# A change to a kernel

A Trainium2 kernel in raw Bass. Each change is traced through the code before it is run; then its result is given, and at the end why.

## The inputs

From the reference program:

~~~python
kernel_name = 'mk_decoder_preln_d2_seqx_r4_8380a1'
~~~

The reference program's inputs, by name, type and shape:

~~~text
x: float32 [64, 128, 256]
ctx_1024: float32 [64, 128, 256]
L0_attn_W_write: float32 [256, 256]
L0_attn_W_read: float32 [256, 256]
L0_attn_W_alpha: float32 [2, 256]
L0_attn_W_beta: float32 [2, 256]
L0_attn_A_log: float32 [2]
L0_attn_dt_bias: float32 [2]
L0_xattn_Wq1: float32 [16, 16]
L0_xattn_bq1: float32 [16]
L0_xattn_Wq2: float32 [16, 16]
L0_xattn_bq2: float32 [16]
L0_xattn_Wk1: float32 [16, 16]
L0_xattn_bk1: float32 [16]
L0_xattn_Wk2: float32 [16, 16]
L0_xattn_bk2: float32 [16]
L0_xattn_Wv1: float32 [16, 16]
L0_xattn_bv1: float32 [16]
L0_xattn_Wv2: float32 [16, 16]
L0_xattn_bv2: float32 [16]
L0_xattn_Wo: float32 [256, 256]
L0_xattn_bo: float32 [256]
L0_ffn_router_w: float32 [4, 256]
L0_ffn_rn_g: float32 [256]
L0_ffn_rn_b: float32 [256]
L0_ffn_w1: float32 [4, 256, 512]
L0_ffn_ln_g: float32 [4, 512]
L0_ffn_ln_b: float32 [4, 512]
L0_ffn_w2: float32 [4, 512, 256]
L0_ffn_on_g: float32 [256]
L0_ffn_on_b: float32 [256]
L1_attn_Wc_down: float32 [256, 128]
L1_attn_Wq_up: float32 [128, 256]
L1_attn_Wkv_up: float32 [128, 32]
L1_attn_Wc_proj: float32 [256, 256]
L1_xattn_wq: float32 [256, 256]
L1_xattn_wk: float32 [256, 256]
L1_xattn_wv: float32 [256, 256]
L1_xattn_wo: float32 [256, 256]
L1_ffn_gate_w: float32 [256, 8]
L1_ffn_w1: float32 [8, 256, 128]
L1_ffn_b1: float32 [8, 128]
L1_ffn_w2: float32 [8, 128, 256]
L1_ffn_b2: float32 [8, 256]
~~~

## The kernel

This version passes the check below. Parts that the changes do not touch are left out, as marked.

~~~python
from contextlib import ExitStack
import concourse.bass as bass
from concourse import mybir
ALU = mybir.AluOpType
ACT = mybir.ActivationFunctionType
F32 = mybir.dt.float32
I32 = mybir.dt.int32
BF16 = mybir.dt.bfloat16
AX = mybir.AxisListType.X
P = 128
D = 256
C = D // P
G = 4
N = G * P
NH = 16
HD = D // NH
QH = 4
# ... lines 18 to 26 left out
E0, H0 = 4, 512
KC0 = H0 // P
E1, H1 = 8, 128
LEVELS = 7
LN_EPS = 1e-5
# ... lines 32 to 39 stand in the diff
    MT=2, IT=2, V_psum=2, Vb=2, lev0=2, lev=12, inv_eye=2, W_psum=10, W=10, U_psum=10, U=10,
    T_psum=10, T=10, v1_psum=2, v1=2, c_psum=2, c_add=2, vnew_psum=2, vnew=2, oT_psum=2, oT=2, y0_psum=2,
    h_psum=6, h_act=6, lat_psum=1, lat=1, q_psum=6, q=6, k_psum=5, km=5, v_psum=5, v=6,
# ... lines 43 to 50 stand in the diff
)
def decoder_kernel(nc, a, out):
    NB = a["x"].shape[0]
# ... lines 54 to 57 left out
    with ExitStack() as ctx:
        def sb(name, shape, dt=F32):
            return ctx.enter_context(nc.sbuf_tensor(name, shape, dt))
        def sem(name):
            return ctx.enter_context(nc.semaphore(name))
        ident = sb("ident", [P, P])
# ... lines 64 to 73 left out
        eps_ln = sb("eps_ln", [P, 1])
# ... lines 75 to 90 left out
        rgb = sb("rgb", [P, C, 2, E0])
        rsum = sb("rsum", [P, 2, E0])
        w1_0 = sb("w1_0", [P, E0, C, H0])
# ... lines 94 to 103 left out
        wq = sb("wq", [P, C, D])
# ... lines 105 to 112 left out
        arena = sb("arena", [P, 26 * G * D])
# ... lines 114 to 122 left out
        xres = cut(15, G, D)
        xn = cut(16, G, D)
        xT = cut(17, C, N)
        ctxT = cut(18, C, N)
        stats = sb("stats", [P, G, 6])
        parts = sb("parts", [P, 4, G])
# ... lines 129 to 134 stand in the diff
        ones = arena[:, 10 * G * D:10 * G * D + P]
        rep16 = arena[0:HD, 10 * G * D + P:10 * G * D + 2 * P].rearrange("p (a b) -> p a b", b=HD)
        qw_raw = arena[0:HD, 10 * G * D + 2 * P:10 * G * D + 2 * P + 6 * HD + 6]
# ... lines 138 to 161 left out
        QT = cut(8, C, N)
# ... lines 163 to 165 left out
        Ssb = cut(21, 4, QH, P)
# ... lines 167 to 171 left out
        r_raw = sb("r_raw", [P, G, E1])
        r_lg = sb("r_lg", [P, G, E1])
# ... lines 174 to 179 left out
        rank = sb("rank", [P, G, E1])
# ... lines 181 to 183 left out
        ust = sb("ust", [P, 4, 6])
        uparts = sb("uparts", [P, 4, G])
        umv = sb("umv", [P, 4, 2])
        ulg = sb("ulg", [P, 4])
        urs = sb("urs", [P, 4])
# ... lines 189 to 193 left out
        xn0 = sb("xn0", [P, G, D])
# ... lines 195 to 216 left out
        bank = [ctx.enter_context(nc.psum_tensor(f"bank{n}", [P, 512], F32)) for n in range(8)]
        S = {name: sem(name) for name in PER}
        loaded_x, loaded_c, stored = sem("loaded_x"), sem("loaded_c"), sem("stored")
        w_loaded, set_pool, set_pe, set_dve = (sem(n) for n in ("w_loaded", "set_pool", "set_pe", "set_dve"))
        ref_step, ref_var, ref_seed, x_norm, chain_step, au_ready, decay_step, y_ready, yT_psum, cum_ready, cum_psum, col_ready, cum_stored, loaded_row, first_step, moved_now, moved_next, loaded_r, sum_step = (
            sem(n) for n in ("ref_step", "ref_var", "ref_seed", "x_norm", "chain_step", "au_ready", "decay_step", "y_ready", "yT_psum", "cum_ready", "cum_psum", "col_ready", "cum_stored", "loaded_row", "first_step", "moved_now", "moved_next", "loaded_r", "sum_step"))
        def nth(it, per, n, ahead=0):
            return it * per + (ahead * per + n)
        def at(it, name, n):
            assert n > 0
            return nth(it, PER[name], n)
# ... lines 228 to 356 left out
        def _(pool):
            n_set = [0]
            def link(ins):
                n_set[0] += 1
                ins.then_inc(set_pool, 1)
                pool.wait_ge(set_pool, n_set[0])
# ... lines 363 to 461 left out
            with pool.Fori(0, NIT) as it:
# ... lines 463 to 472 left out
                pool.tensor_tensor(xres[:, :, :], xres[:, :, :], xn0[:, :, :], ALU.add).then_inc(S["xin_used"], 1)
                linked = [0]
                def link(operation, *operands, known=False, behind=0):
                    if linked[0] > behind and not known:
                        pool.wait_ge(chain_step, nth(it, CHAIN_STEPS, linked[0] - behind))
                    operation(*operands).then_inc(chain_step, 1)
                    linked[0] += 1
                src = xn_next[:, :, :]
                pool.wait_ge(moved_next, nth(it, 16, 16))
                chain_products(pool, link, src, 0)
                pool.wait_ge(S["xn"], at(it, "xn", 4))
# ... lines 484 to 490 stand in the diff
                chain_links(pool, link, 1, 0, 8)
                chain_links(pool, link, 1, 8, 16)
                chain_products(pool, link, src, 2)
                chain_links(pool, link, 2, 0, 8)
                chain_links(pool, link, 2, 8, 16)
                pool.wait_ge(S["xT_dve"], at(it, "xT_dve", 4))
                chain_products(pool, link, src, 3)
                assert linked[0] == CHAIN_READ, linked[0]
                chain_links(pool, link, 3, 0, 16)
                chain_end(pool, link)
                assert linked[0] == CHAIN_STEPS, linked[0]
# ... lines 502 to 508 left out
        def _(act):
# ... lines 510 to 512 left out
            def variance_seed(n):
                act.wait_ge(ref_var, n + 1)
                act.activation(row[:, 2, :], row[:, 1, :], ACT.Ln).then_inc(ref_seed, 1)
                act.wait_ge(ref_seed, n * 2 + 1)
                act.activation(row[:, 3, :], row[:, 2, :], ACT.Exp, scale=0.5).then_inc(ref_seed, 1)
            def key_squares(it, a, ready, src):
                act.wait_ge(ready, nth(it, 16, 16))
                for g in range(G):
                    for h in range(DH):
                        n = g * DH + h
                        act.activation(rk[:, n, :], src[:, g, h * P:(h + 1) * P], ACT.Square, accum_out=ssq[:, n:n + 1]).then_inc(S["rk_sq"], 1)
            def key_scale(it, a):
                act.preload_act_table_set(LN_TABLE)
                act.wait_ge(S["rk_max"], nth(it, 1, 1, a))
                act.activation(rnl[:, :], ssq[:, :], ACT.Ln, scale=2.0 ** 40).then_inc(S["rk_log"], 1)
                act.preload_act_table_set(LN_EXP_TABLE)
                act.wait_ge(S["rk_log"], nth(it, 1, 1, a))
                act.activation(rns[:, :], rnl[:, :], ACT.Exp, scale=-0.5, bias=ln_shift[:, 0:1]).then_inc(S["rk_rs"], 1)
            def key_copies(it, a):
                for h in range(DH):
                    act.wait_ge(S["rk_psum"], nth(it, 2, h + 1, a))
                    act.activation(rkT[:, h, :, 1:P + 1], heads(bank[4 + h][:, :]), ACT.Copy).then_inc(S["rkT"], 1)
                for c in range(C):
                    act.wait_ge(S["ax_psum"], nth(it, 2, c + 1, a))
                    act.activation(xT[:, c, :], bank[2 + c][:, :], ACT.Copy).then_inc(S["ax"], 1)
            def beta_exp(it, a):
                act.wait_ge(S["ab_psum"], nth(it, 1, 1, a))
                act.activation(col[:, :, :].rearrange("p g h -> p (g h)"), bank[7][:, 0:G * DH], ACT.Exp, scale=-1.0).then_inc(S["beta_exp"], 1)
            def decay_exp(it, a):
                act.wait_ge(S["dec_mask"], nth(it, 1, 1, a))
                act.activation(dec[:, :, :], dec[:, :, :], ACT.Relu, scale=-1.0).then_inc(S["dec_min"], 1)
                act.wait_ge(S["dec_min"], nth(it, 1, 1, a))
                act.activation(dec[:, :, :], dec[:, :, :], ACT.Exp, scale=-1.0).then_inc(S["dec_exp"], 1)
            for n in range(2):
                variance_seed(n)
            key_squares(0, 0, moved_now, xn0)
            key_scale(0, 0)
            key_copies(0, 0)
# ... lines 551 to 561 stand in the diff
                        act.wait_ge(S["hl_mean"], at(it, "hl_mean", 2 * s + m + 1))
                        act.activation(lnv[:, two], mv[:, two, 1], ACT.Ln, bias=eps_ln[:, 0:1]).then_inc(S["hl_log"], 1)
                        act.wait_ge(S["hl_log"], at(it, "hl_log", 2 * s + m + 1))
# ... lines 565 to 571 stand in the diff
                        for h in range(DH):
                            n = 2 * (l - 1) + h
                            act.wait_ge(S["W_psum"], at(it, "W_psum", n + 1))
                            act.activation(Wm[:, h, :], bank[2 + h][:, :], ACT.Copy).then_inc(S["W"], 1)
                    if l < LEVELS - 2:
                        for h in range(DH):
                            n = 2 * l + h
                            act.wait_ge(S["T_psum"], at(it, "T_psum", n + 1))
                            act.activation(Tm[:, h, :], bank[h][:, :], ACT.Copy).then_inc(S["T"], 1)
                    if l == 0:
                        act.wait_ge(S["ctx_psum"], at(it, "ctx_psum", 1))
                        act.activation(ctxT[:, 0, :], bank[2][:, :], ACT.Copy).then_inc(S["ctxT_act"], 1)
                    if l in (3, 4):
                        act.wait_ge(S["V_psum"], at(it, "V_psum", l - 2))
                        act.activation(Vb[:, 2 * (l - 3):2 * (l - 3) + 2, :].rearrange("p g d -> p (g d)"), bank[6 + l - 3][:, :], ACT.Copy).then_inc(S["Vb"], 1)
                for h in range(DH):
                    act.wait_ge(S["v1_psum"], at(it, "v1_psum", h + 1))
                    act.activation(vnew[:, h, :], bank[6 + h][:, :], ACT.Copy).then_inc(S["v1"], 1)
                variance_seed(it + 2)
                for h in range(DH):
                    act.wait_ge(S["oT_psum"], at(it, "oT_psum", h + 1))
                    act.activation(oT[:, h, :], bank[2 + h][:, :], ACT.Copy).then_inc(S["oT"], 1)
                def attention(a_no):
                    for u in range(QUADS + 8):
# ... lines 596 to 602 stand in the diff
                            if v >= 2:
                                act.wait_ge(S["pv"], at(it, "pv", a_no * QUADS + v - 1))
                            act.activation(PT[:, v % 2], bank[3 + v % 2][:, :].rearrange("p (h q) -> p h q", h=QH), ACT.Copy).then_inc(S["pt"], 1)
                        if u >= 5 and (u - 5) % 4 == 3 and (u - 5) // 4 < G:
                            b = (u - 5) // 4
                            act.wait_ge(S["pv"], at(it, "pv", a_no * QUADS + 4 * b + 4))
                            act.activation(osb[:, b % 2, :], bank[5][:, :], ACT.Copy).then_inc(S["o_sb"], 1)
                        if u >= 7 and (u - 7) % 4 == 3 and (u - 7) // 4 < G:
                            b = (u - 7) // 4
                            act.wait_ge(S["attT_psum"], at(it, "attT_psum", a_no * G + b + 1))
                            act.activation(attT[:, :, b * P:(b + 1) * P],
                                           bank[7][:, 0:C * P].rearrange("p (c t) -> p c t", c=C), ACT.Copy).then_inc(S["attT"], 1)
                def key_masks(a_no, c, src, bias):
                    act.wait_ge(S["k_psum"], at(it, "k_psum", KM_BEFORE[a_no] + c + 1))
# ... lines 617 to 622 left out
                half_rstd(0)
                for n, k in enumerate((1, 2, 0)):
                    if k == 2:
                        xT_copy(1)
                    for c in range(C):
                        act.wait_ge(S["h_psum"], at(it, "h_psum", n * C + c + 1))
                        act.activation(hT[:, k, c, :], bank[(4, 4, 2)[k] + c][:, :], ACT.Tanh, bias=bcol[:, 2 * k:2 * k + 1]).then_inc(S["h_act"], 1)
                for c in range(C):
                    key_masks(0, c, bank[6 + c], True)
                act.preload_act_table_set(LN_EXP_TABLE)
                attention(0)
# ... lines 634 to 645 stand in the diff
                        key_squares(it, 1, moved_next, xn_next)
                    if e == 2:
                        key_scale(it, 1)
                    for k in range(KC0):
                        n = e * KC0 + k
                        act.wait_ge(S["zT_psum"], at(it, "zT_psum", n + 1))
                        act.activation(zT[:, e % 2, k, :], bank[4 + n % 2][:, :], ACT.Relu,
                                       scale=lng[:, e, k:k + 1], bias=lnb[:, e, k:k + 1]).then_inc(S["zT"], 1)
                        if n == 1:
                            gate_exp(0)
                half_rstd(2)
                key_copies(it, 1)
                half_rstd(3)
                beta_exp(it, 1)
                xT_copy(3)
                act.wait_ge(S["lat_psum"], at(it, "lat_psum", 1))
# ... lines 662 to 671 stand in the diff
                gate_exp(1)
                for e in range(E1):
                    act.wait_ge(S["h1_psum"], at(it, "h1_psum", e + 1))
                    act.activation(h1[:, e, :], bank[2 + e % 2][:, :], ACT.Gelu, bias=b1_1[:, e:e + 1]).then_inc(S["h1"], 1)
                    if e == 5:
                        act.wait_ge(S["gT_psum"], at(it, "gT_psum", 1))
                        act.activation(gT[:, :], bank[7][0:E1, :], ACT.Copy).then_inc(S["gT"], 1)
# ... lines 679 to 681 left out
                act.dma_start(out_d[it], xres[:, :, :]).then_inc(stored, 16)
            act.wait_ge(stored, 16 * NIT)
        @block.tensor
        def _(pe):
            mm, tr = pe.matmul, pe.transpose
            pe.wait_ge(w_loaded, 16 * len(loads))
            pe.wait_ge(set_pool, SET_POOL)
            for m in range(2):
                for ce in range(C):
                    for cd in range(C):
                        ins = tr(bank[m][:, cd * D + ce * P:cd * D + ce * P + P], w_nat[:, m, ce, cd * P:(cd + 1) * P], ident[:, :])
            mm(bank[2][:, 0:6 * HD + 6], rep16[:, :, :].rearrange("p a b -> p (a b)"), qw_raw[:, :], start=True, stop=True).then_inc(set_pe, 1)
            pe.wait_ge(set_dve, 1)
# ... lines 695 to 700 stand in the diff
                    mm(bank[scratch][:, :], identb[:, :], causal[:, :, :].rearrange("p h t -> p (h t)"), start=True, stop=True)
            def decay_rows(n, banks):
                pe.wait_ge(y_ready, n + 1)
                keep_busy(1, banks - 1)
                tr(bank[banks][0:SEQS, 0:P], y_nat[:, :], ident[:, :]).then_inc(yT_psum, 1)
            def decay_columns(n, banks):
                pe.wait_ge(cum_ready, n + 1)
                keep_busy(1, banks - 1)
                tr(bank[banks][:, P:P + SEQS], cum_all[:, :], ident[0:SEQS, 0:SEQS]).then_inc(cum_psum, 1)
            def key_features(it, a, src):
# ... lines 711 to 725 left out
            def gram(it, a):
                pe.wait_ge(S["rkT"], nth(it, 2, 2, a))
                for h in range(DH):
                    for g in range(G):
                        ins = mm(bank[4 + h][:, g * P:(g + 1) * P], rkT[:, h, g, 0:P], rkT[:, h, g, 0:P], start=True, stop=True)
                    ins.then_inc(S["G_psum"], 1)
            key_features(0, 0, xn0)
# ... lines 733 to 736 left out
            with pe.Fori(0, NIT) as it:
                def to_features(s):
                    if s == 0:
                        pe.wait_ge(moved_now, nth(it, 16, 16))
# ... lines 741 to 749 stand in the diff
                pe.wait_ge(S["MT"], at(it, "MT", 1))
                to_features(0)
                def context(c):
                    if c == 0:
                        pe.wait_ge(loaded_c, nth(it, 16, 16))
                    for g in range(G):
                        ins = tr(bank[2 + c][:, g * P:(g + 1) * P], ctx_in[:, g, c * P:(c + 1) * P], ident[:, :])
                    ins.then_inc(S["ctx_psum"], 1)
                def read_scores(h):
                    pe.wait_ge(S["xT_dve" if h else "xT_act"], at(it, "xT_act", 1))
# ... lines 760 to 835 left out
                def attention(a_no, masked, chunks, w_out):
                    base = a_no * QUADS
                    for u in range(QUADS + 8):
# ... lines 839 to 860 left out
                        if u >= 4 and u - 4 < QUADS:
# ... lines 862 to 864 left out
                            if v % 4 == 0 and g > 0:
                                pe.wait_ge(S["o_sb"], at(it, "o_sb", a_no * G + g))
# ... lines 867 to 869 left out
                        if u >= 6 and (u - 6) % 4 == 3 and (u - 6) // 4 < G:
                            b = (u - 6) // 4
                            pe.wait_ge(S["o_sb"], at(it, "o_sb", a_no * G + b + 1))
                            if b > 0:
                                pe.wait_ge(S["attT"], at(it, "attT", a_no * G + b))
# ... lines 875 to 882 left out
                def project(a_no, g, w_out):
                    pe.wait_ge(S["attT"], at(it, "attT", a_no * G + g + 1))
# ... lines 885 to 888 left out
                def att_features(a_no, b):
                    pe.wait_ge(S["o_norm"], at(it, "o_norm", a_no * G + b + 1))
# ... lines 891 to 893 left out
                def tanh_layer(k, banks, src):
                    for c in range(C):
                        mm(bank[banks + c][:, :], Wblk[:, 2 * k].rearrange("p a b -> p (a b)"), src[:, c, :], start=True, stop=True).then_inc(S["h_psum"], 1)
                tanh_layer(1, 4, ctxT)
                tanh_layer(2, 2, ctxT)
                pe.wait_ge(S["res"], at(it, "res", 2))
                to_features(1)
                for c in range(C):
                    pe.wait_ge(S["h_act"], at(it, "h_act", c + 1))
                    mm(bank[6 + c][:, :], Wblk[:, 3].rearrange("p a b -> p (a b)"), hT[:, 1, c, :], start=True, stop=True).then_inc(S["k_psum"], 1)
                xT_ready(1)
                tanh_layer(0, 4, xT)
                pe.wait_ge(S["h_act"], at(it, "h_act", 4))
                for g in range(G):
                    for c in range(C):
                        ins = mm(bank[2 + g // 2][:, (g % 2) * D + c * P:(g % 2) * D + (c + 1) * P], hT[:, 2, c, g * P:(g + 1) * P], Wblk[:, 5].rearrange("p a b -> p (a b)"), start=True, stop=True)
                    if g % 2:
                        ins.then_inc(S["v_psum"], 1)
                for c in range(C):
                    pe.wait_ge(S["h_act"], at(it, "h_act", 4 + c + 1))
                    mm(bank[4 + c][:, :], Wblk[:, 1].rearrange("p a b -> p (a b)"), hT[:, 0, c, :], start=True, stop=True).then_inc(S["q_psum"], 1)
# ... lines 915 to 923 stand in the diff
                        pe.wait_ge(S["z"], at(it, "z", 4 * (e - 1) + g + 1))
                    for c in range(C):
                        ins = mm(bank[g][:, :], xT[:, c, g * P:(g + 1) * P], w1_0[:, e, c, :], start=(c == 0), stop=(c == C - 1))
                    ins.then_inc(S["up_psum"], 1)
                for g in range(G):
                    up(0, g)
                for g in range(G):
                    for c in range(C):
                        ins = mm(bank[7][:, g * E0:(g + 1) * E0], xT[:, c, g * P:(g + 1) * P], rgb[:, c, 0, :], start=(c == 0), stop=(c == C - 1))
                ins.then_inc(S["r_psum"], 1)
                keep_busy(8, 4)
                for e in range(E0):
                    for k in range(KC0):
# ... lines 937 to 941 left out
                        for g in range(G):
                            ins = tr(bank[4 + n % 2][:, g * P:(g + 1) * P], z[:, e % 2, g, k * P:(k + 1) * P], ident[:, :])
                        ins.then_inc(S["zT_psum"], 1)
                        if e + 1 < E0:
                            up(e + 1, k)
                    pe.wait_ge(S["zT"], at(it, "zT", KC0 * (e + 1)))
                    for g in range(G):
                        if g % 2 == 0:
# ... lines 950 to 956 stand in the diff
                            ins.then_inc(S["dn_psum"], 1)
                key_features(it, 1, xn_next)
                pe.wait_ge(S["acc"], at(it, "acc", 16))
                beta_columns(it, 1)
                keep_busy(20, 2)
                to_features(3)
                xT_ready(3)
                for c in range(C):
                    ins = mm(bank[2][:, :], Wcd[:, c, :], xT[:, c, :], start=(c == 0), stop=(c == C - 1))
                ins.then_inc(S["lat_psum"], 1)
                pe.wait_ge(S["lat"], at(it, "lat", 1))
                mm(bank[3][:, :], Wkr[:, :, :].rearrange("p a b -> p (a b)"), latT, start=True, stop=True).then_inc(S["k_psum"], 1)
                for c in range(C):
                    mm(bank[4 + c][:, :], Wqu[:, c * P:(c + 1) * P], latT, start=True, stop=True).then_inc(S["q_psum"], 1)
                for g in range(G):
                    ins = mm(bank[2][:, g * HD:(g + 1) * HD], latT[:, g * P:(g + 1) * P], Wkv[:, HD:2 * HD], start=True, stop=True)
# ... lines 973 to 975 left out
                attention(1, True, 1, Wcp)
                for m in range(C):
# ... lines 978 to 990 stand in the diff
                        ins = mm(bank[6 + m][:, :], wq[:, c, m * P:(m + 1) * P], xT[:, c, :], start=(c == 0), stop=(c == C - 1))
                    ins.then_inc(S["q_psum"], 1)
# ... lines 993 to 995 left out
                keep_busy(14, 2)
                to_features(5)
# ... lines 998 to 1002 left out
                for e in range(E1):
# ... lines 1004 to 1008 left out
                    if e == 5:
                        pe.wait_ge(S["g_w"], at(it, "g_w", 2))
# ... lines 1011 to 1035 left out
        def _(dve):
            n_set = [0]
            def link(ins):
                n_set[0] += 1
                ins.then_inc(set_dve, 1)
                dve.wait_ge(set_dve, n_set[0])
# ... lines 1042 to 1044 left out
            link(dve.tensor_tensor(rgb[:, :, 1, :], rwT[:, :, :], rn_b[:, :].unsqueeze(2).broadcast_to([P, C, E0]), ALU.mult))
            link(dve.tensor_scalar(dw[1].bitcast(I32), dw[0].bitcast(I32), HIGH_BITS, None, ALU.bitwise_and))
            link(dve.tensor_tensor(dw[2][:, :, :], dw[0], dw[1], ALU.subtract))
            dve.wait_ge(set_pe, 1)
# ... lines 1049 to 1051 left out
                link(dve.tensor_tensor(Wblk[:, n], bank[2][:, n * HD:(n + 1) * HD].unsqueeze(1).broadcast_to([P, HPC, HD]),
                                       headmask[:, :].unsqueeze(2).broadcast_to([P, HPC, HD]), ALU.mult))
            link(dve.tensor_copy(bcol[:, :], bank[2][:, 6 * HD:6 * HD + 6]))
# ... lines 1055 to 1060 stand in the diff
            r = lambda n: row[:, n, :]
            run = {"n": 0, "at": 0, "before": 0, "ref": 0, "decay": 0, "d": 0}
            def step(ins):
# ... lines 1064 to 1097 left out
            def exact_variance():
# ... lines 1099 to 1101 left out
                ts(r(1), r(1), 1.0 / D, LN_EPS, MUL, ADD).then_inc(ref_var, 1)
# ... lines 1103 to 1300 left out
            decay_column(3)
            with dve.Fori(0, NIT) as it:
# ... lines 1303 to 1318 stand in the diff
                    dve.tensor_tensor(pt[:, 0, :], pt[:, 0, :], pt[:, 2, :], ALU.mult).then_inc(S[name + "_fix"], 1)
# ... lines 1320 to 1331 stand in the diff
                    wait("hl_stats", 4 * s + 2 * m + 2)
                    dve.memset(parts[:, 1, 0:1], 0.0)
                    for g in (2 * m, 2 * m + 1):
                        ins = dve.bn_aggr(mv[:, g, :], stats[:, g, :])
                    ins.then_inc(S["hl_mean"], 1)
                def half_root(s, m):
                    two = slice(2 * m, 2 * m + 2)
                    wait("hl_mean", 2 * s + m + 1)
                    dve.tensor_scalar(parts[:, 2, two], mv[:, two, 1], -0.5, -0.5 * LN_EPS, ALU.mult, ALU.add).then_inc(S["hl_var"], 1)
                    wait("hl_var", 2 * s + m + 1)
                    wait("hl_rstd", 2 * s + m + 1)
                    dve.tensor_tensor(parts[:, 0, two], rstd[:, two], rstd[:, two], ALU.mult).then_inc(S["hl_fix"], 1)
                    wait("hl_fix", 6 * s + 3 * m + 1)
                    dve.tensor_tensor(parts[:, 0, two], parts[:, 0, two], parts[:, 2, two], ALU.mult).then_inc(S["hl_fix"], 1)
                    wait("hl_fix", 6 * s + 3 * m + 2)
                    dve.scalar_tensor_tensor(out=rstd[:, two], in0=parts[:, 0, two], scalar=1.5, in1=rstd[:, two], op0=ALU.add, op1=ALU.mult).then_inc(S["hl_fix"], 1)
                    wait("hl_fix", 6 * s + 3 * m + 3)
                def layer_norm(s, src, add):
                    for m in range(2):
                        if add:
                            add(m)
                        half_stats(s, m, src)
                    for m in range(2):
                        half_root(s, m)
                        for g in (2 * m, 2 * m + 1):
# ... lines 1357 to 1363 stand in the diff
                    dve.tensor_tensor(MT[:, h, :], bank[4 + h][:, :], decb[:, h, :], ALU.mult).then_inc(S["MT"], 1)
                    wait("MT", h + 1)
                    dve.tensor_tensor(heads(Um[:, h, :]), heads(MT[:, h, :]), levmask[:, 0, :].unsqueeze(1).broadcast_to([P, G, P]), ALU.mult).then_inc(S["lev0"], 1)
                    wait("lev0", h + 1)
                    dve.tensor_tensor(heads(Um[:, h, :]), heads(Um[:, h, :]), ident[:, :].unsqueeze(1).broadcast_to([P, G, P]), ALU.add).then_inc(S["inv_eye"], 1)
                xT_copy(0)
# ... lines 1370 to 1397 left out
                def add_y0(m):
                    wait("y0_psum", m + 1)
                    dve.tensor_tensor(xres[:, 2 * m:2 * m + 2, :].rearrange("p g d -> p (g d)"), xres[:, 2 * m:2 * m + 2, :].rearrange("p g d -> p (g d)"), bank[m][:, :], ALU.add).then_inc(S["res"], 1)
                    wait("res", m + 1)
                def attention(a_no):
                    base = a_no * QUADS
                    for u in range(QUADS + 8):
                        if u < QUADS:
# ... lines 1406 to 1411 left out
                            dve.tensor_tensor(Ssb[:, u % 4], sc, smax[:, u, :].unsqueeze(2).broadcast_to([P, QH, P]), ALU.subtract).then_inc(S["s_sub"], 1)
# ... lines 1413 to 1429 left out
                def add_y(a_no, first, m):
                    wait("y_psum", 2 * a_no + m + 1)
                    dve.tensor_tensor(xres[:, 2 * m:2 * m + 2, :].rearrange("p g d -> p (g d)"), xres[:, 2 * m:2 * m + 2, :].rearrange("p g d -> p (g d)"), bank[m][:, :], ALU.add).then_inc(S["res"], 1)
                    wait("res", first + m + 1)
                def v_heads(m, banks, bias):
                    dst = V2[:, 2 * m:2 * m + 2, :, 0:HD].rearrange("p g h d -> p (g h) d")
                    src = bank[banks + m][:, :].rearrange("p (n d) -> p n d", d=HD)
# ... lines 1437 to 1446 left out
                for c in range(C):
                    wait("q_psum", c + 1)
                    dve.tensor_scalar(QT[:, c, :], bank[4 + c][:, :], bcol[:, 1:2], None, ALU.add).then_inc(S["q"], 1)
                attention(0)
                wait("bias_res", 1)
                def gates(n, E):
                    wait_rank = lambda name: wait(name, n + 1)
                    dve.tensor_reduce(gmx[:, :], r_raw[:, :, 0:E], AX, ALU.max).then_inc(S["g_max"], 1)
                    wait_rank("g_max")
                    dve.tensor_tensor(r_lg[:, :, 0:E], r_raw[:, :, 0:E], gmx[:, :].unsqueeze(2).broadcast_to([P, G, E]), ALU.subtract).then_inc(S["g_sub"], 1)
                    wait_rank("g_exp")
                    dve.tensor_reduce(gsm[:, :], gp[:, :, 0:E], AX, ALU.add).then_inc(S["g_sum"], 1)
                    wait_rank("g_sum")
                    dve.reciprocal(grc[:, :], gsm[:, :]).then_inc(S["g_rec"], 1)
                    wait_rank("g_rec")
                    dve.tensor_tensor(gp[:, :, 0:E], gp[:, :, 0:E], grc[:, :].unsqueeze(2).broadcast_to([P, G, E]), ALU.mult).then_inc(S["g_prob"], 1)
                    wait_rank("g_prob")
# ... lines 1464 to 1468 left out
                    ins2.then_inc(S["g_cmp"], 1)
                    wait_rank("g_cmp")
# ... lines 1471 to 1473 left out
                    ins.then_inc(S["g_lt"], 1)
                    wait_rank("g_lt")
                    for g in range(G):
                        ins = dve.tensor_tensor(cmp1[:, g, 0:E, 0:E], cmp1[:, g, 0:E, 0:E], cmp2[:, g, 0:E, 0:E], ALU.add)
                    ins.then_inc(S["g_cnt"], 1)
                    wait_rank("g_cnt")
                    for g in range(G):
                        ins = dve.tensor_reduce(rank[:, g, 0:E], cmp1[:, g, 0:E, 0:E], AX, ALU.add)
                    ins.then_inc(S["g_rank"], 1)
                    wait_rank("g_rank")
                    dve.tensor_scalar(gsel[:, :, 0:E], rank[:, :, 0:E], 1.5, None, ALU.is_lt).then_inc(S["g_sel"], 1)
                    wait_rank("g_sel")
                    dve.tensor_tensor(gtop[:, :, 0:E], gp[:, :, 0:E], gsel[:, :, 0:E], ALU.mult).then_inc(S["g_top"], 1)
# ... lines 1487 to 1512 stand in the diff
                    dve.reciprocal(grc[:, :], gsm[:, :]).then_inc(S["g_trec"], 1)
                    wait("g_trec", 1)
                    dve.tensor_tensor(gate[:, :, 0:E0], gtop[:, :, 0:E0], grc[:, :].unsqueeze(2).broadcast_to([P, G, E0]), ALU.mult).then_inc(S["g_w"], 1)
                    wait("g_w", 1)
                for e in range(E0 + 1):
                    if e < E0:
# ... lines 1519 to 1526 stand in the diff
                            dve.tensor_scalar(z[:, e % 2, g, :], bank[g][:, :], umv[:, g, 0:1], urs[:, g:g + 1], ALU.subtract, ALU.mult).then_inc(S["z"], 1)
                    if e == 0:
# ... lines 1529 to 1552 left out
                def mixture_norm(m):
                    half_root(2, m)
                    for g in (2 * m, 2 * m + 1):
                        dve.scalar_tensor_tensor(out=acc[:, g, :], in0=acc[:, g, :], scalar=mv[:, g, 0:1], in1=ong_row[:, :], op0=ALU.subtract, op1=ALU.mult).then_inc(S["moe_g"], 1)
# ... lines 1557 to 1560 left out
                    ins.then_inc(S["res"], 1)
                    wait("res", 4 + m + 1)
                layer_norm(3, xres, mixture_norm)
                xT_copy(3)
                beta_rows(it, 1)
                for c in range(C):
                    wait("q_psum", 2 + c + 1)
                    dve.tensor_copy(QT[:, c, :], bank[4 + c][:, :]).then_inc(S["q"], 1)
                wait("v_psum", 3)
                for m in range(2):
                    for g in (2 * m, 2 * m + 1):
# ... lines 1572 to 1585 stand in the diff
                wait("gl_psum", 1)
                dve.tensor_copy(r_raw[:, :, :], bank[6][:, 0:G * E1].rearrange("p (g e) -> p g e", e=E1)).then_inc(S["g_ge"], 1)
                wait("g_ge", 2)
                gates(1, E1)
                dve.tensor_tensor(gate[:, :, :], gsel[:, :, :], gsm[:, :].unsqueeze(2).broadcast_to([P, G, E1]), ALU.mult).then_inc(S["g_w"], 1)
# ... lines 1591 to 1597 left out
                for m in range(2):
                    wait("b2_psum", m + 1)
                    dve.tensor_tensor(xres[:, 2 * m:2 * m + 2, :].rearrange("p g d -> p (g d)"), xres[:, 2 * m:2 * m + 2, :].rearrange("p g d -> p (g d)"), bank[m][:, :], ALU.add).then_inc(S["acc1"], 1)
# ... lines 1601 to 1607 left out
                assert run["ref"] == REF_STEPS, run["ref"]
# ... lines 1609 to 1614 left out
ROOT_STEPS = 41
REF_BEFORE = 224
CHAIN_STEPS = 594
# ... lines 1618 to 1626 stand in the diff
    import concourse.bacc as _bacc
    from concourse import mybir as _mybir
    from concourse.bass_utils import run_bass_kernel_spmd as _run
# ... lines 1630 to 1640 left out
~~~

## The check

Each version is built for the chip and then run in the instruction-level simulator with its race detector on. The run must end, and the outputs must be finite and agree with the reference within bounds. A version can fail by a data race, a semaphore race, a deadlock, NaN or inf, wrong values, a read of memory that it has not written, or a refusal by the build. The simulator fills memory that was never written with NaN and refuses most reads of bytes that still belong to an earlier tile.

## Change 1, to the kernel above

~~~diff
--- before.py
+++ after.py
@@ -32,8 +32,8 @@
 MASKED = -1e30
 SCALE = HD ** -0.5
 PER = dict(
-    ln_stats=4, ln_mean=1, ln_var=1, ln_log=1, ln_rstd=1, ln_fix=3,
-    hl_stats=4 * 6, hl_mean=2 * 6, hl_var=2 * 6, hl_log=2 * 6, hl_rstd=2 * 6, hl_fix=6 * 6, xn=4 * 5, xT_psum=2 * 6, xT_act=6, xT_dve=6,
+    ln_stats=1, ln_mean=1, ln_var=1, ln_log=1, ln_rstd=1, ln_fix=3,
+    hl_stats=4 * 6, hl_mean=2 * 6, hl_var=2 * 6, hl_log=2 * 6, hl_rstd=2 * 6, hl_fix=6 * 6, xn=4 * 3, xT_psum=2 * 6, xT_act=6, xT_dve=6,
     ctx_psum=2, ctxT_act=1, ctxT_dve=1, rk_sq=8, rk_max=1, rk_log=1, rk_rs=1, rk=1, rk_psum=2,
     rkT=2, ax_psum=2, ax=2, ab_psum=1, beta_exp=1, beta=3, dec_neg=1, dec_jump=2,
     dec_off=2, dec_diff=2, dec_mask=1, dec_min=1, dec_exp=1, dec_beta=2, G_psum=2, R_psum=2,
@@ -43,8 +43,8 @@
     s_psum=48, s_max=48, s_sub=48, p_exp=48, t_psum=48, pt=48, pv=48, o_sb=12, otr_psum=12,
     o_rec=12, o_norm=12, attT_psum=12, attT=12, y_psum=6,
     res=10, bias_res=2, xin_used=1,
-    r_psum=1, r_fix=3, g_max=2, g_sub=2, g_exp=2, g_sum=2, g_rec=2, g_prob=2,
-    g_cmp=2, g_lt=2, g_cmp2=2, g_ge=2, g_cnt=2, g_rank=2, g_sel=2, g_top=2, g_tsum=2, g_trec=1, g_w=2,
+    r_psum=1, r_fix=2, g_max=2, g_sub=2, g_exp=2, g_sum=2, g_rec=2, g_prob=2,
+    g_cmp=2, g_lt=2, g_ge=2, g_cnt=2, g_rank=2, g_sel=2, g_top=2, g_tsum=2, g_trec=1, g_w=2,
     up_psum=16, up_stats=16, up_mean=4, up_var=4, up_log=4, up_rstd=4, up_fix=3 * 4, z=16, zT_psum=16, zT=16, dn_psum=8, acc=16,
     moe_g=4,
     gl_psum=1, gT_psum=1, gT=1, h1_psum=8, h1=8, b2_psum=2, y1_psum=16, acc1=34,
@@ -129,6 +129,9 @@
         mv = sb("mv", [P, G, 2])
         lnv = sb("lnv", [P, G])
         rstd = sb("rstd", [P, G])
+        hvar = sb("hvar", [P, G])
+        hrs = sb("hrs", [P, G])
+        half_eps = sb("half_eps", [P, G])
         w_nat = cut(4, 2, C, D)
         headmask = arena[:, 11 * G * D:11 * G * D + HPC]
         rwT = cut(12, C, E0)
@@ -484,7 +487,7 @@
                 pool.tensor_tensor(xres[:, :, :], xres[:, :, :], bo_row[:, :].unsqueeze(1).broadcast_to([P, G, D]), ALU.add).then_inc(S["bias_res"], 1)
                 pool.wait_ge(ref_step, nth(it, REF_STEPS, REF_BEFORE + ROOT_STEPS))
                 chain_links(pool, link, 0, 0, 14)
-                pool.wait_ge(S["xn"], at(it, "xn", 8))
+                pool.wait_ge(S["hl_mean"], at(it, "hl_mean", 4))
                 pool.tensor_tensor(xres[:, :, :], xres[:, :, :], onb_row[:, :].unsqueeze(1).broadcast_to([P, G, D]), ALU.add).then_inc(S["bias_res"], 1)
                 chain_links(pool, link, 0, 14, 16)
                 chain_products(pool, link, src, 1)
@@ -551,11 +554,11 @@
             beta_exp(0, 0)
             decay_exp(0, 0)
             with act.Fori(0, NIT) as it:
-                def ln_rstd(n):
-                    act.wait_ge(S["ln_mean"], at(it, "ln_mean", n + 1))
-                    act.activation(lnv[:, :], mv[:, :, 1], ACT.Ln, bias=eps_ln[:, 0:1]).then_inc(S["ln_log"], 1)
-                    act.wait_ge(S["ln_log"], at(it, "ln_log", n + 1))
-                    act.activation(rstd[:, :], lnv[:, :], ACT.Exp, scale=-0.5).then_inc(S["ln_rstd"], 1)
+                def second_rstd():
+                    act.wait_ge(S["ln_mean"], at(it, "ln_mean", 1))
+                    act.activation(lnv[:, :], hvar[:, :], ACT.Ln, bias=eps_ln[:, 0:1]).then_inc(S["ln_log"], 1)
+                    act.wait_ge(S["ln_log"], at(it, "ln_log", 1))
+                    act.activation(hrs[:, :], lnv[:, :], ACT.Exp, scale=-0.5).then_inc(S["ln_rstd"], 1)
                 def half_rstd(s):
                     for m in range(2):
                         two = slice(2 * m, 2 * m + 2)
@@ -565,7 +568,7 @@
                         act.activation(rstd[:, two], lnv[:, two], ACT.Exp, scale=-0.5).then_inc(S["hl_rstd"], 1)
                 def xT_copy(s):
                     act.wait_ge(S["xT_psum"], at(it, "xT_psum", 2 * s + 1))
-                    act.activation(xT[:, 0, :], bank[0 if s else 6][:, :], ACT.Copy).then_inc(S["xT_act"], 1)
+                    act.activation(xT[:, 0, :], bank[XT_BANKS[s][0]][:, :], ACT.Copy).then_inc(S["xT_act"], 1)
                 xT_copy(0)
                 for l in range(LEVELS - 1):
                     if l > 0:
@@ -596,7 +599,12 @@
                         if u >= 2 and u - 2 < QUADS:
                             v = u - 2
                             act.wait_ge(S["s_sub"], at(it, "s_sub", a_no * QUADS + v + 1))
-                            act.activation(Ssb[:, v % 4], Ssb[:, v % 4], ACT.Exp, scale=SCALE).then_inc(S["p_exp"], 1)
+                            if a_no == 2:
+                                if v == 0:
+                                    act.wait_ge(S["hl_fix"], at(it, "hl_fix", 6 * 4 + 6))
+                                act.activation(Ssb[:, v % 4], Ssb[:, v % 4], ACT.Exp, scale=rstd[:, v // 4:v // 4 + 1]).then_inc(S["p_exp"], 1)
+                            else:
+                                act.activation(Ssb[:, v % 4], Ssb[:, v % 4], ACT.Exp, scale=SCALE).then_inc(S["p_exp"], 1)
                         if u >= 3 and u - 3 < QUADS:
                             v = u - 3
                             act.wait_ge(S["t_psum"], at(it, "t_psum", a_no * QUADS + v + 1))
@@ -634,12 +642,12 @@
                 def gate_exp(n):
                     act.wait_ge(S["g_sub"], at(it, "g_sub", n + 1))
                     act.activation(gp[:, :, 0:(E0, E1)[n]], r_lg[:, :, 0:(E0, E1)[n]], ACT.Exp).then_inc(S["g_exp"], 1)
+                xT_copy(2)
                 half_rstd(1)
-                xT_copy(2)
-                ln_rstd(0)
+                second_rstd()
                 for e in range(E0):
                     act.wait_ge(S["up_mean"], at(it, "up_mean", e + 1))
-                    act.activation(ulg[:, :], umv[:, :, 1], ACT.Ln, bias=eps_ln[:, 0:1]).then_inc(S["up_log"], 1)
+                    act.activation(ulg[:, :], uparts[:, 2, :], ACT.Ln, scale=-2.0).then_inc(S["up_log"], 1)
                     act.wait_ge(S["up_log"], at(it, "up_log", e + 1))
                     act.activation(urs[:, :], ulg[:, :], ACT.Exp, scale=-0.5).then_inc(S["up_rstd"], 1)
                     if e == 1:
@@ -662,10 +670,10 @@
                 act.activation(latT, bank[2][:, :], ACT.Copy).then_inc(S["lat"], 1)
                 key_masks(1, 0, bank[3], False)
                 attention(1)
-                half_rstd(4)
                 key_masks(2, 0, bank[2], False)
                 xT_copy(4)
                 key_masks(2, 1, bank[3], False)
+                half_rstd(4)
                 attention(2)
                 half_rstd(5)
                 xT_copy(5)
@@ -695,6 +703,14 @@
             for c in range(C):
                 ins = mm(bank[3][:, 0:2 * E0], ones[:, :], rgb[:, c].rearrange("p a e -> p (a e)"), start=(c == 0), stop=(c == C - 1))
             ins.then_inc(set_pe, 1)
+            for e in range(E0):
+                for c in range(C):
+                    ins = mm(bank[4 + e][:, :], ones[:, :], w1_0[:, e, c, :], start=(c == 0), stop=(c == C - 1))
+                ins.then_inc(set_pe, 1)
+            pe.wait_ge(set_dve, SET_ROUTER)
+            for c in range(C):
+                ins = mm(bank[3][:, 0:D], ones[:, :], wq[:, c, :], start=(c == 0), stop=(c == C - 1))
+            ins.then_inc(set_pe, 1)
             pe.wait_ge(set_dve, SET_DVE)
             def keep_busy(n, scratch):
                 for _ in range(n):
@@ -741,9 +757,19 @@
                     for c in range(C):
                         for g in range(G):
                             if c == 0 and s > 0:
-                                pe.wait_ge(S["xn"], at(it, "xn", 4 * (s - 1) + g + 1))
-                            ins = tr(bank[c if s else 6 + c][:, g * P:(g + 1) * P], (xn if s else xn0)[:, g, c * P:(c + 1) * P], ident[:, :])
+                                pe.wait_ge(S["xn"], at(it, "xn", 2 * (s - 1) + g + 1))
+                            ins = tr(bank[XT_BANKS[s][c]][:, g * P:(g + 1) * P], (xn if s else xn0)[:, g, c * P:(c + 1) * P], ident[:, :])
                         ins.then_inc(S["xT_psum"], 1)
+                def residual_features(s, added, fill):
+                    for m in range(2):
+                        pe.wait_ge(S["res"], at(it, "res", added + m + 1))
+                        for c in range(C):
+                            for g in (2 * m, 2 * m + 1):
+                                ins = tr(bank[XT_BANKS[s][c]][:, g * P:(g + 1) * P], xres[:, g, c * P:(c + 1) * P], ident[:, :])
+                            if m:
+                                ins.then_inc(S["xT_psum"], 1)
+                        if m == 0:
+                            keep_busy(fill, 5)
                 def xT_ready(s):
                     pe.wait_ge(S["xT_act"], at(it, "xT_act", s + 1))
                     pe.wait_ge(S["xT_dve"], at(it, "xT_dve", s + 1))
@@ -915,9 +941,7 @@
                 pe.wait_ge(S["q"], at(it, "q", 2))
                 pe.wait_ge(S["v"], at(it, "v", 2))
                 attention(0, False, C, Wo0)
-                keep_busy(14, 2)
-                pe.wait_ge(S["res"], at(it, "res", 4))
-                to_features(2)
+                residual_features(2, 2, 3)
                 xT_ready(2)
                 def up(e, g):
                     if e > 0:
@@ -950,7 +974,7 @@
                             if e > 0:
                                 pe.wait_ge(S["acc"], at(it, "acc", 4 * (e - 1) + g + 2))
                             else:
-                                pe.wait_ge(S["r_fix"], at(it, "r_fix", 1))
+                                pe.wait_ge(S["r_fix"], at(it, "r_fix", 2))
                         for k in range(KC0):
                             ins = mm(bank[6 + g // 2][:, (g % 2) * D:(g % 2 + 1) * D], zT[:, e % 2, k, g * P:(g + 1) * P], w2_0[:, e, k, :], start=(k == 0), stop=(k == KC0 - 1))
                         if g % 2:
@@ -978,13 +1002,13 @@
                     for c in range(C):
                         ins = mm(bank[2 + m][:, :], wk[:, c, m * P:(m + 1) * P], ctxT[:, c, :], start=(c == 0), stop=(c == C - 1))
                     ins.then_inc(S["k_psum"], 1)
+                pe.wait_ge(S["res"], at(it, "res", 8))
+                residual_features(4, 6, 0)
                 for g in range(G):
                     for c in range(C):
                         ins = mm(bank[4 + g // 2][:, (g % 2) * D:(g % 2 + 1) * D], ctxT[:, c, g * P:(g + 1) * P], wv[:, c, :], start=(c == 0), stop=(c == C - 1))
                     if g % 2:
                         ins.then_inc(S["v_psum"], 1)
-                keep_busy(21, 6)
-                to_features(4)
                 xT_ready(4)
                 for m in range(C):
                     for c in range(C):
@@ -1055,6 +1079,16 @@
             link(dve.tensor_tensor(halfbias[:, :], halfmask[:, :], bcol[:, 3:4].broadcast_to([P, QH]), ALU.mult))
             dve.wait_ge(set_pe, 2)
             link(dve.tensor_copy(rsum[:, :, :].rearrange("p a e -> p (a e)"), bank[3][:, 0:2 * E0]))
+            assert n_set[0] == SET_ROUTER, n_set[0]
+            for c in range(C):
+                link(dve.scalar_tensor_tensor(out=rgb[:, c, 0, :], in0=rsum[:, 0, :], scalar=-1.0 / D, in1=rgb[:, c, 0, :], op0=ALU.mult, op1=ALU.add))
+            for e in range(E0):
+                dve.wait_ge(set_pe, 3 + e)
+                for c in range(C):
+                    link(dve.scalar_tensor_tensor(out=w1_0[:, e, c, :], in0=bank[4 + e][:, :], scalar=-1.0 / D, in1=w1_0[:, e, c, :], op0=ALU.mult, op1=ALU.add))
+            dve.wait_ge(set_pe, 3 + E0)
+            for c in range(C):
+                link(dve.scalar_tensor_tensor(out=wq[:, c, :], in0=bank[3][:, 0:D], scalar=-1.0 / D, in1=wq[:, c, :], op0=ALU.mult, op1=ALU.add))
             assert n_set[0] == SET_DVE, n_set[0]
             tt, ts, stt = dve.tensor_tensor, dve.tensor_scalar, dve.scalar_tensor_tensor
             MUL, ADD, SUB = ALU.mult, ALU.add, ALU.subtract
@@ -1303,16 +1337,23 @@
                 run["at"], run["n"], run["d"], run["before"], run["ref"], run["decay"] = it, 2, 1, REF_BEFORE, 0, 0
                 def wait(name, n):
                     dve.wait_ge(S[name], at(it, name, n))
-                def row_moments(st, pt, out, n, name):
-                    wait(name + "_stats", 4 * n + 4)
-                    dve.memset(pt[:, 1, 0:1], 0.0)
-                    for g in range(G):
-                        ins = dve.bn_aggr(out[:, g, :], st[:, g, :])
-                    ins.then_inc(S[name + "_mean"], 1)
-                    wait(name + "_mean", n + 1)
-                    dve.tensor_scalar(pt[:, 2, :], out[:, :, 1], -0.5, -0.5 * LN_EPS, ALU.mult, ALU.add).then_inc(S[name + "_var"], 1)
-                def refine(rs, out, pt, n, name):
-                    wait(name + "_var", n + 1)
+                def hidden_moments(n):
+                    wait("up_stats", 4 * n + 4)
+                    dve.memset(uparts[:, 1, 0:1], 0.0)
+                    for g in range(G):
+                        ins = dve.bn_aggr(umv[:, g, :], ust[:, g, :])
+                    ins.then_inc(S["up_var"], 1)
+                    wait("up_var", n + 1)
+                    dve.scalar_tensor_tensor(out=uparts[:, 2, :], in0=umv[:, :, 1], scalar=-0.5, in1=half_eps[:, :], op0=ALU.mult, op1=ALU.add).then_inc(S["up_mean"], 1)
+                def second_variance():
+                    dve.tensor_tensor(parts[:, 0, :], rstd[:, :], rstd[:, :], ALU.mult).then_inc(S["ln_stats"], 1)
+                    wait("ln_stats", 1)
+                    dve.tensor_tensor(hvar[:, :], parts[:, 0, :], mv[:, :, 1], ALU.mult).then_inc(S["ln_mean"], 1)
+                    dve.tensor_scalar(half_eps[:, :], mv[:, :, 1], -0.5 * LN_EPS, -0.5 * LN_EPS * LN_EPS, ALU.mult, ALU.add)
+                    wait("ln_mean", 1)
+                    dve.tensor_scalar(parts[:, 2, :], hvar[:, :], -0.5, -0.5 * LN_EPS, ALU.mult, ALU.add).then_inc(S["ln_var"], 1)
+                def refine(rs, pt, n, name, moments):
+                    wait(moments, n + 1)
                     wait(name + "_rstd", n + 1)
                     dve.tensor_tensor(pt[:, 0, :], rs[:, :], rs[:, :], ALU.mult).then_inc(S[name + "_fix"], 1)
                     wait(name + "_fix", 3 * n + 1)
@@ -1320,12 +1361,6 @@
                     wait(name + "_fix", 3 * n + 2)
                     dve.scalar_tensor_tensor(out=rs[:, :], in0=pt[:, 0, :], scalar=1.5, in1=rs[:, :], op0=ALU.add, op1=ALU.mult).then_inc(S[name + "_fix"], 1)
                     wait(name + "_fix", 3 * n + 3)
-                def row_stats(n, src, ready):
-                    for g in range(G):
-                        if ready:
-                            ready(g)
-                        dve.bn_stats(stats[:, g, :], src[:, g, :]).then_inc(S["ln_stats"], 1)
-                    row_moments(stats, parts, mv, n, "ln")
                 def half_stats(s, m, src):
                     for g in (2 * m, 2 * m + 1):
                         dve.bn_stats(stats[:, g, :], src[:, g, :]).then_inc(S["hl_stats"], 1)
@@ -1357,7 +1392,7 @@
                             dve.tensor_scalar(xn[:, g, :], src[:, g, :], mv[:, g, 0:1], rstd[:, g:g + 1], ALU.subtract, ALU.mult).then_inc(S["xn"], 1)
                 def xT_copy(s):
                     wait("xT_psum", 2 * s + 2)
-                    dve.tensor_copy(xT[:, 1, :], bank[1 if s else 7][:, :]).then_inc(S["xT_dve"], 1)
+                    dve.tensor_copy(xT[:, 1, :], bank[XT_BANKS[s][1]][:, :]).then_inc(S["xT_dve"], 1)
                 for h in range(DH):
                     wait("G_psum", h + 1)
                     wait("dec_beta", h + 1)
@@ -1487,26 +1522,24 @@
                     wait_rank("g_top")
                     dve.tensor_reduce(gsm[:, :], gtop[:, :, 0:E], AX, ALU.add).then_inc(S["g_tsum"], 1)
                     wait_rank("g_tsum")
-                layer_norm(1, xres, lambda m: add_y(0, 2, m))
+                add_y(0, 2, 0)
+                half_stats(1, 0, xres)
+                add_y(0, 2, 1)
                 xT_copy(2)
-                row_stats(0, xn, lambda g: wait("xn", 4 + g + 1))
-                refine(rstd, mv, parts, 0, "ln")
+                half_stats(1, 1, xres)
+                half_root(1, 0)
+                half_root(1, 1)
+                second_variance()
+                wait("ln_var", 1)
                 def router():
+                    refine(hrs, parts, 0, "ln", "ln_var")
+                    dve.tensor_tensor(hrs[:, :], hrs[:, :], rstd[:, :], ALU.mult).then_inc(S["r_fix"], 1)
+                    wait("r_fix", 1)
                     wait("r_psum", 1)
-                    dve.tensor_copy(r_raw[:, :, 0:E0], bank[7][:, 0:G * E0].rearrange("p (g e) -> p g e", e=E0)).then_inc(S["r_fix"], 1)
-                    wait("r_fix", 1)
-                    for g in range(G):
-                        ins = dve.tensor_scalar(rank[:, g, 0:E0], rsum[:, 0, :], mv[:, g, 0:1], -1.0, ALU.mult, ALU.mult)
+                    for g in range(G):
+                        ins = dve.scalar_tensor_tensor(out=r_raw[:, g, 0:E0], in0=bank[7][:, g * E0:(g + 1) * E0], scalar=hrs[:, g:g + 1], in1=rsum[:, 1, :], op0=ALU.mult, op1=ALU.add)
                     ins.then_inc(S["r_fix"], 1)
                     wait("r_fix", 2)
-                    dve.tensor_tensor(r_raw[:, :, 0:E0], r_raw[:, :, 0:E0], rank[:, :, 0:E0], ALU.add).then_inc(S["r_fix"], 1)
-                    wait("r_fix", 3)
-                    for g in range(G):
-                        ins = dve.scalar_tensor_tensor(out=r_lg[:, g, 0:E0], in0=r_raw[:, g, 0:E0], scalar=rstd[:, g:g + 1], in1=rsum[:, 1, :], op0=ALU.mult, op1=ALU.add)
-                    ins.then_inc(S["g_cmp2"], 1)
-                    wait("g_cmp2", 1)
-                    dve.tensor_copy(r_raw[:, :, 0:E0], r_lg[:, :, 0:E0]).then_inc(S["g_cmp2"], 1)
-                    wait("g_cmp2", 2)
                     gates(0, E0)
                     dve.tensor_scalar(gsm[:, :], gsm[:, :], 1e-8, None, ALU.add).then_inc(S["g_ge"], 1)
                     wait("g_ge", 1)
@@ -1519,8 +1552,8 @@
                         for g in range(G):
                             wait("up_psum", 4 * e + g + 1)
                             dve.bn_stats(ust[:, g, :], bank[g][:, :]).then_inc(S["up_stats"], 1)
-                        row_moments(ust, uparts, umv, e, "up")
-                        refine(urs, umv, uparts, e, "up")
+                        hidden_moments(e)
+                        refine(urs, uparts, e, "up", "up_mean")
                         for g in range(G):
                             if e >= 2:
                                 wait("zT_psum", KC0 * (e - 1))
@@ -1572,14 +1605,18 @@
                         ins = dve.tensor_copy(V2[:, g, :, 0:HD], bank[2][:, g * HD:(g + 1) * HD].unsqueeze(1).broadcast_to([P, NH, HD]))
                     ins.then_inc(S["v"], 1)
                 attention(1)
-                layer_norm(4, xres, lambda m: add_y(1, 6, m))
+                for m in range(2):
+                    add_y(1, 6, m)
+                    half_stats(4, m, xres)
                 xT_copy(4)
                 for m in range(2):
                     wait("v_psum", 3 + m + 1)
                     v_heads(m, 4, False).then_inc(S["v"], 1)
                 for c in range(C):
                     wait("q_psum", 4 + c + 1)
-                    dve.tensor_copy(QT[:, c, :], bank[6 + c][:, :]).then_inc(S["q"], 1)
+                    dve.tensor_scalar(QT[:, c, :], bank[6 + c][:, :], SCALE, None, ALU.mult).then_inc(S["q"], 1)
+                half_root(4, 0)
+                half_root(4, 1)
                 attention(2)
                 layer_norm(5, xres, lambda m: add_y(2, 8, m))
                 xT_copy(5)
@@ -1618,9 +1655,11 @@
 DECAY_STEPS = 82
 SUM_STEPS = 37
 SET_POOL = 63
-SET_DVE = 14
+SET_ROUTER = 14
+SET_DVE = 26
 KM_BEFORE = (0, 2, 3)
 S_BANKS = (0, 1, 2, 6)
+XT_BANKS = ((6, 7), (0, 1), (2, 6), (0, 1), (0, 1), (0, 1))
 _OUTS = [((64, 128, 256), 'float32')]
 def kernel(**inputs):
     import numpy as _np
~~~

### Trace

1. The hunks in order.
 - PER: `ln_stats` 4→1, `xn` 20→12, `r_fix` 3→2; `g_cmp2` goes.
 - New SBUF: `hvar`, `hrs`, `half_eps`, each [P, 4].
 - Pool: the second bias add waits on `hl_mean` 4 instead of `xn` 8.
 - ACT: `ln_rstd` becomes `second_rstd`; `xT_copy` takes banks from `XT_BANKS`; attention 2 exponentiates with `rstd`; `xT_copy(2)` and `half_rstd(4)` move; `ulg` comes from `uparts`.
 - PE setup: column sums of `w1_0` into banks 4..7 and of `wq` into bank 3.
 - PE loop: `xn` indices; `residual_features(2)` and `(4)` transpose `xres`; the dn wait becomes `r_fix` 2; two `keep_busy` calls go.
 - DVE setup: centres `rgb`, `w1_0`, `wq`.
 - DVE loop: `hidden_moments`, `second_variance`, a new router, reordered norms 1 and 4, `QT` times `SCALE`.
 - Constants: `SET_ROUTER` 14, `SET_DVE` 26, `XT_BANKS`.

2. Setup counts. `set_pe`: 1 after the `rep16` product, 2 after the router sums, 3..6 for e = 0..3 (E0 = 4), 7 for `wq`. DVE waits for 3 + e and then 3 + E0 = 7, which match. DVE links: 14 + 2 + 4·2 + 2 = 26 = `SET_DVE`. PE waits for `set_dve` 14, and DVE reaches that needing only `set_pe` 2, so there is no cycle.

3. Setup memory. Is bank 3 overwritten while DVE copies `rsum`? The copy is link 14, and PE waits for `SET_ROUTER` before the `wq` sums. Is `w1_0` rewritten while PE reads it? DVE waits for the sum of that e. Is `rgb` rewritten under the router product? `dve.wait_ge(set_pe, 2)` precedes. Banks 4..7 receive 512 fp32 columns each, exactly one bank. The vector operands are one PSUM and one SBUF tensor with an immediate scalar, which is legal.

4. `ones` lies in arena slot 10 and is now read until `set_pe` 7. Could another engine reuse slot 10 earlier? PE starts its features only after `SET_DVE` 26; the start waits of ACT and pool, and most owners of slots, are left out. The printed lines show no early writer.

5. Algebra of the mixture. The weights become W minus column mean, so raw x gives (x − mean)·W, which is the old product divided by `rstd`. Its variance is therefore larger by 1/rstd² = v + eps, so eps must become eps(v + eps). `half_eps` = −0.5·eps·v − 0.5·eps², and `uparts[2]` = −0.5·var + `half_eps`. ACT takes Ln with scale −2, hence the right root; `refine` uses the same half value. Router: `hvar` = rstd²·v, the mean of the normalised row is 0, and `hrs` times `rstd` multiplies the raw logits before `rsum[:, 1]` is added. This agrees with the removed formula.

6. `half_eps` has no increment; is its later DVE reader ordered? `parts[:, 2, :]` follows it on the same queue with `ln_var`, and `wait("ln_var", 1)` stands before the expert loop. The Trainium skill's PSUM page says that the VectorE queue is strict FIFO, and the many `ins.then_inc` after loops use the last instruction the same way. Accepted on that ground.

7. The second norm's chain: `ln_stats` 1, `ln_mean` 1, then ACT's `ln_log` and `ln_rstd`, then `ln_fix` 1..3, each waited. `hvar` is written before ACT reads it (`ln_mean`), and `hrs` before `refine` (`ln_rstd`). `lnv` is reused only by ACT, whose wait for `ln_mean` 1 follows DVE's wait for `hl_rstd` 4. `rstd` is final after `half_root(1, 1)` waits for `hl_fix` 12. ACT rewrites it in `half_rstd(2)` only after `hl_mean` 5, which DVE issues after the router.

8. Norm 1, features. `res` runs 1,2 / 3,4 / 5,6 / 7,8 / 9,10. `residual_features(2, 2, 3)` waits for 3 and 4, right for `add_y(0, 2, m)`. The transposes go to banks 2 and 6 while DVE may still read bank 1 for the second half: different banks. DVE's score reads from banks 2 and 6 precede `add_y` in its queue. The filler goes to bank 5; PE already waited for all four `attT`, which follow ACT's `o_sb` reads. `xT_psum` reaches 5 and 6 only in the m = 1 pass, so ACT's wait for 5 and DVE's wait for 6 see whole tiles. ACT reads bank 2 while PE fills 6. `xT_ready(2)` then guards the reuse of bank 2 by `up`.

9. Does pool's bias add overwrite `xres` under PE's new reads? The old wait was `xn` 8; the new one, `hl_mean` 4, by itself covers bn_stats only. But DVE runs `xT_copy(2)`, which waits for `xT_psum` 6, ahead of `half_stats(1, 1)`, the source of `hl_mean` 4. Both last transposes have therefore finished; PE completes matmuls in program order, so the earlier ones have too. Pool is ordered through DVE.

10. Remaining `xn` users: norms 0, 3, 5 give 12 increments. `to_features(1)`, `(3)`, `(5)` wait for 2(s−1)+g+1 = 1..4, 5..8, 9..12. Pool's printed `xn` 4 is still norm 0.

11. Expert loop. `hidden_moments(e)`: `up_var` e+1, then `up_mean` e+1; ACT waits for `up_mean`, `refine` for `up_mean` and `up_rstd`. For e = 3 all are 4, with `up_fix` 10..12. The next trip rewrites `uparts` only after `refine` met `up_rstd`, so ACT has read it. The dn products into bank 7 wait for `r_fix` 2, which follows the reads of bank 7 by the router. Bank 6 was released by `xT_ready(2)`. `gates(0)` reads `r_raw` after `r_fix` 2.

12. Norm 4. PE waits for `res` 8 before transposing into banks 0 and 1, which `add_y` reads; both reads are finished. `xT_psum` 9 and 10 meet ACT's 9 and DVE's 10. The `v` products take 4 and 5, `q` 6 and 7 after `xT_ready(4)`; their last readers precede `attT` or `res` 8.

13. Could the moved `half_rstd(4)` form a cycle? ACT: masks, `xT_copy(4)`, mask, `half_rstd(4)`. DVE issues `hl_mean` 9 and 10 before `xT_copy(4)`, and its `half_root(4)` comes after `v` and `q` copies that need only PE. PE needs `xT_act` 5 from ACT, which stands before `half_rstd(4)`. No cycle appears.

14. Attention 2. ACT waits for `hl_fix` 30 = 6·4 + 6, the last of norm 4. Quad v uses `rstd` column v // 4: quads 0..3 column 0, quads 12..15 column 3, as `o_sb` block b collects 4b..4b+3. The score partition is the query, since the maximum is per partition and head over the keys, so a [P, 1] scale fits. `QT` carries 0.25 and `rstd` is positive, so the maximum stays valid. ACT rewrites `rstd` only in `half_rstd(5)`, after its wait for `hl_mean` 11, which DVE raises behind `y_psum` 5 and so behind PE's waits for every `p_exp`.

15. Space grows by 48 bytes of payload per partition. The total cannot be formed from the printed lines.

16. Weighing: no fault follows. The riskiest new access is PE's read of `xres` beside pool's bias add, closed by DVE's `wait("xT_psum", 2 * s + 2)` before the half that feeds `hl_mean` 4. The longer life of `ones` and rounding in the router's choice remain as small doubts. The forecast is a pass.

Verdict before the run: it passes the check (chance of passing: 83 in 100).

### Result

The version passed the check. It also gave the right result on a Trainium2 chip.

## Why change 1 passed

A near version failed with a data race:

~~~text
RaceCondition: Single-core race (core 0)
WRITE(arena) without proper synchronization with prior op READ(arena) which is DVE instruction #1086, but this WRITE is only synchronized with DVE instructions through #1085.
Prior Instruction I-7900 : DVE BNStats out=[dt.float32@stats_set+12:[[24, 128], [1, 6]]] in=[dt.float32@arena_set+15872:[[26624, 128], [1, 256]]]  update:S[hl_stats]++1
Current Instruction I-975 :  PL TensorTensor wait:S[xT_dve]>=R[Pool_tmp_972] out=[dt.float32@arena_set+15360:[[26624, 128], [1, 1024]]] in=[dt.float32@arena_set+15360:[[26624, 128], [1, 1024]], dt.float32@onb_row_set:[[256, 128], [0, 4], [1, 256]]] op=AluOpType.add  update:S[bias_res]++1
~~~

From that version to this one:

~~~diff
--- before.py
+++ after.py
@@ -488,5 +488,5 @@
                 pool.wait_ge(ref_step, nth(it, REF_STEPS, REF_BEFORE + ROOT_STEPS))
                 chain_links(pool, link, 0, 0, 14)
-                pool.wait_ge(S["xT_dve"], at(it, "xT_dve", 3))
+                pool.wait_ge(S["hl_mean"], at(it, "hl_mean", 4))
                 pool.tensor_tensor(xres[:, :, :], xres[:, :, :], onb_row[:, :].unsqueeze(1).broadcast_to([P, G, D]), ALU.add).then_inc(S["bias_res"], 1)
                 chain_links(pool, link, 0, 14, 16)
~~~

The tightest place is Pool's in-place add of `onb_row` into `xres`. Normalisation 1 no longer writes `xn` from `xres`, so the old `xn` 8 wait has no counterpart. What must finish first is now two kinds of read: PE's transposes of `xres` and DVE's `bn_stats`.

DVE's order is `add_y(0, 2, 1)`, `xT_copy(2)`, `half_stats(1, 1, xres)`. The copy waits for `xT_psum` 6, so all transposes are done. The second half then waits for `hl_stats` 8 before its `bn_aggr` raises `hl_mean` to 4. One Pool wait, `at(it, "hl_mean", 4)`, therefore covers both kinds.

The near version waited for `xT_dve` 3, raised by `xT_copy(2)`, which is issued before the second half's statistics. Its message fits: the read starts at 15872 = 15360 + 512, which is `xres` group 2, and updates `hl_stats`. The Pool add writes from 15360 over all 1024 elements, synchronised only through DVE #1085 while the read is #1086. Likely #1085 is that copy.

The rule comes from the message: a write needs proper synchronization that covers the prior read. Semaphores as the link between independent engines come from the Trainium skill's architecture page. In the kernel before the change, `xn` 8 followed every statistic and every normalised write.

The trace in hindsight. The forecast was right. Step 9 decided it: it saw that `hl_mean` 4 covers the `bn_stats` reads and that `xT_copy(2)` carries the PE reads ahead of it. Step 16 names only the PE half as the riskiest; the near run broke on the `bn_stats` half, which step 9 had already closed.

No step that the forecast rests on is false. Step 3 is loose in one place: its "one PSUM and one SBUF tensor" fits the `w1_0` and `wq` updates, but the `rgb` updates read `rsum` and `rgb`, both in SBUF.

The pass settles, for the simulator, the doubts about `ones` in slot 10 (step 4) and about router rounding (step 16); the chip result was also right. Step 4 rested on left-out owners of the arena, and step 8's "all four `attT`" on left-out `project` calls. Step 6 took queue order and the wait for `ln_var` as enough for `half_eps`; the DVE instruction that raises `ln_var` and that wait lie between its writer and reader.

To carry over. When a normalisation is folded away so that several engines read the residual directly, check that the wait before the next in-place write is raised after the last of those reads, statistics included, and not by a copy issued between them.
